# A change to a kernel

A Trainium2 kernel in raw Bass. Each change is traced through the code before it is run; then its result is given, and at the end why.

## The inputs

From the reference program:

~~~python
kernel_name = 'mk_seq_postln_d2_jaxref_r4_d88a14'
~~~

The reference program's inputs, by name, type and shape:

~~~text
L0_attn_x: float32 [4, 2048, 256]
L0_attn_Wq: float32 [256, 256]
L0_attn_bq: float32 [256]
L0_attn_Wk: float32 [256, 256]
L0_attn_bk: float32 [256]
L0_attn_Wv: float32 [256, 256]
L0_attn_bv: float32 [256]
L0_attn_Wo: float32 [256, 256]
L0_attn_bo: float32 [256]
L0_attn_orf: float32 [64, 16]
L0_ffn_w_gate: float32 [704, 256]
L0_ffn_w_up: float32 [704, 256]
L0_ffn_w_down: float32 [256, 704]
L1_attn_wq: float32 [256, 256]
L1_attn_wk_a: float32 [64, 256]
L1_attn_wk_b: float32 [256, 64]
L1_attn_wv_a: float32 [64, 256]
L1_attn_wv_b: float32 [256, 64]
L1_attn_wo: float32 [256, 256]
L1_ffn_w_router: float32 [256, 8]
L1_ffn_wi: float32 [8, 256, 1024]
L1_ffn_wo: float32 [8, 1024, 256]
~~~

## The kernel

This version passes the check below. Parts that the changes do not touch are left out, as marked.

~~~python
from collections import Counter
from contextlib import ExitStack
from itertools import chain
import numpy as np
import concourse.bass as bass
from concourse import mybir
F32 = mybir.dt.float32
BF16 = mybir.dt.bfloat16
I32 = mybir.dt.int32
U32 = mybir.dt.uint32
ALU = mybir.AluOpType
ACT = mybir.ActivationFunctionType
AX = mybir.AxisListType.X
P = 128
NT = 64
D = 256
# ... lines 17 to 29 left out
def keys_order(b):
# ... lines 31 to 33 left out
    for C in range(4 * b, 4 * b + 4):
# ... lines 35 to 42 left out
    yield [("kv", 16 * b + 14)]
    yield [("kv", 16 * b + 15), ("kvs", b)]
    yield [("kvt", b)]
def queries_order(b, chunks, way):
    stats = None
    for c in chunks:
# ... lines 49 to 59 stand in the diff
        stats = C
    yield []
    yield [("ap0", C)]
def beside_queries(plan, b, keys, weights):
    behind = {"q": (0, 2), "nq": (2,), "pq": (0, 1, 0, 1), "num": (0, 2), "o": (0, 1)}
    for units in queries_order(b, range(4), 0):
        plan += units + next(weights, [])
        for name, C in (u[:2] for u in units if u[0] in behind):
# ... lines 68 to 173 left out
def make_plan():
    plan, prepared, ready, rows, bg = [], set(), set(), set(), []
# ... lines 176 to 209 left out
        units = next(mx, None)
        if units:
            plan.extend(units)
            rows.update(u[1:] for u in units if u[0] == "R2")
# ... lines 214 to 219 stand in the diff
        beside_queries(plan, b, k, w)
        together(plan, k)
        if b == 1:
            together(plan, w)
            plan.extend(("rl", C) for C in range(8, CH))
    together(plan, queries_order(3, (0, 2), 0), queries_order(3, (1, 3), 1), chain(inputs_order(0), inputs_order(1)))
    plan.append(("phase1",))
# ... lines 227 to 234 left out
    for T in range(-1, NT + 7):
# ... lines 236 to 259 left out
        if T in (6, 8, 10, 12):
# ... lines 261 to 325 left out
        for stages in (("ob", "oc"), ("od",), ("oe",), ("og",)):
# ... lines 327 to 348 left out
        self.eng, self.seen = eng, {}
    def wait_ge(self, sem, value):
        if self.seen.get(sem.name, 0) < value:
            self.eng.wait_ge(sem, value)
            self.seen[sem.name] = value
A_STAGES = ("S", "R1", "pt", "pa", "px", "pp", "pv")
D_STAGES = ("M", "fo", "r6", "r8", "im")
def program(nc, t, ctx):
    plan = make_plan()
    at, a_no, d_no = {}, {}, {}
    before = {s: {} for s in ("num", "o", "wt")}
# ... lines 360 to 362 left out
        at[step] = times[step[0]]
# ... lines 364 to 369 left out
    def sem(name):
        return ctx.enter_context(nc.semaphore(name))
# ... lines 372 to 374 left out
    bank = lambda i, n=1: ps[:, 512 * i:512 * (i + n)]
# ... lines 376 to 407 left out
    WT = {n: take(f"W{n}T", [P, 2, 256]) for n in "qkvo"}
    bqk = {n: take(f"b{n}", [P, 2]) for n in "qk"}
    bvo = {n: take(f"b{n}", [P, 256]) for n in "vo"}
    Wblk = take("Wblk", [P, 512])
    n8 = take("n8", [P, 8])
    nq = take("nq", [P, 2, 96])
# ... lines 414 to 421 left out
    va = [take(f"va{i}", [P, 4, 16, 32]) for i in range(2)]
    ns = [take(f"ns{i}", [P, 4, 16]) for i in range(2)]
    phi = [take(f"phi{i}", [P, 1024]) for i in range(3)]
    phq = [take(f"phq{i}", [P, 4, 512]) for i in range(2)]
    rB = take("rB", [P, 512])
# ... lines 427 to 429 left out
    aT = [take(f"aT{i}", [P, 2, 512]) for i in range(2)]
# ... lines 431 to 554 left out
    for e, o in enumerate((0, 8192, 24576, stack_at, 4096, 12288, 16384, 28672)):
        top[0] = o
        wi.append(take(f"wi_e{e}", [P, 2, 1024]))
        wo.append(take(f"wo_e{e}", [P, 8, 256]))
    eo = [dram(f"eo{g}", (SLOTS + 1, D)) for g in range(2)]
    x1d = dram("x1d", (8192, D))
    x2d = dram("x2d", (8192, D))
    qd = dram("qd", (4, 6, 256, 2048), BF16)
    kd = dram("kd", (4, 6, 256, 2048), BF16)
    vdr = dram("vdr", (4, 16, 4, P, P))
    rd = dram("rd", (4, 512))
    (pe_k, pe_v, pe_kn, pe_phi, pe_kv, pe_kvt, pe_q, pe_nq, pe_pq, pe_den, pe_num, pe_o, pe_wt, pe_tt, pe_up,
     pe_dn, pe_fold, pe_A, pe_D, pe_V, pe_xt, pe_eu, pe_ed) = (sem(n) for n in (
# ... lines 568 to 580 stand in the diff
     pool_ps, pool_R2, pool_at) = (sem(n) for n in (
        "pool_setup", "pool_res", "pool_k2", "pool_phi", "pool_q", "pool_pq", "pool_eps",
        "pool_eps1", "pool_rstd", "pool_shift", "dve_wr", "pool_qx", "pool_ps", "pool_R2", "pool_at"))
    (ld_ident, ld_k, ld_v, ld_n, ld_orf, ld_q, ld_o, ld_selq, ld_w, ld_l1, ld_l2, ld_xc, ld_eb, ld_route, ld_rows, ld_at, ld_pk, ld_den) = (
        sem(n) for n in ("ld_ident", "ld_k", "ld_v", "ld_n", "ld_orf", "ld_q", "ld_o", "ld_selq", "ld_w", "ld_l1",
                         "ld_l2", "ld_xc", "ld_eb", "ld_route", "ld_rows", "ld_at", "ld_pk", "ld_den"))
    st_clear, st_x1, st_x2, st_parts, st_rd = (sem(n) for n in ("st_clear", "st_x1", "st_x2", "st_parts", "st_rd"))
    ld_x = [sem(f"ld_x{i}") for i in range(8)]
    ld_xk, ld_xq, ld_qk, ld_gp = (
        [sem(f"{n}{i}") for i in range(2)]
        for n in ("ld_xk", "ld_xq", "ld_qk", "ld_gp"))
    st_vst = [sem(f"st_vst{i}") for i in range(3)]
    ld_qm = [sem(f"ld_qm{i}") for i in range(4)]
    ld_we = [sem(f"ld_we{i}") for i in range(8)]
    ld_gx, st_of, st_fin, pool_of, dve_iv, pe_yt, act_yt = (
        sem(n) for n in ("ld_gx", "st_of", "st_fin", "pool_of", "dve_iv", "pe_yt", "act_yt"))
    st_er = [sem(f"st_er{i}") for i in range(6)]
# ... lines 598 to 617 left out
    v_bank = lambda C, g: bank(5 + g if C < 4 else 0)
    def tensor_program(eng):
        w = Once(eng)
        def mm(out, a, b, start=True, stop=True, skip=False):
            return eng.matmul(out, a, b, start=start, stop=stop, skip_group_check=skip)
        def tr(out, a, n=P):
            return eng.transpose(out, a, ident[0:n, 0:n])
        def k(C, ht):
# ... lines 626 to 628 left out
            if C < 4:
                if ht and C:
                    w.wait_ge(act_kn, at["kn", C - 1])
# ... lines 632 to 635 left out
            elif C % 4:
                w.wait_ge(act_kn, at["kn", C - 1])
            else:
                w.wait_ge(dve_kvt, C // 4)
            mm(o, WT["k"][:, 0, ht * P:(ht + 1) * P], xk[i][:, 0, :], True, False)
# ... lines 641 to 652 stand in the diff
                for k in range(2):
                    d = mm(v_bank(C, g)[:, 256 * j:256 * j + 256], xk[i][:, k, (2 * g + j) * P:(2 * g + j + 1) * P], WT["v"][:, k, :], k == 0, k == 1)
            d.then_inc(pe_v, 1)
        def kn(C):
# ... lines 657 to 663 stand in the diff
            d.then_inc(pe_kn, 1)
        def phi_(n):
            C, j = divmod(n, 4)
            w.wait_ge(act_k, at["k", C, 1])
            w.wait_ge(dve_setup, 4)
            if n:
                w.wait_ge(dve_phi, n)
            for ht in range(2):
                d = mm(bank(1 + ht), kT[C % 2][:, ht, j * P:(j + 1) * P], Wblk)
            d.then_inc(pe_phi, 1)
# ... lines 674 to 680 stand in the diff
            for G in range(4):
                for k in range(4):
                    h = 8 * (G // 2) + 2 * k + G % 2
# ... lines 684 to 689 stand in the diff
            w.wait_ge(act_kn, at["kn", 4 * b + 3])
            tr(bank(0)[:, 0:P], kvS[:, 0:P])
            tr(bank(0)[:, P:2 * P], kvS[:, P:2 * P]).then_inc(pe_kvt, 1)
        def wt(m, a):
# ... lines 694 to 700 stand in the diff
                if m == 2:
                    d = tr(bank(7)[0:n, kt * P:(kt + 1) * P], wxn[:, kt * 704 + a * P:kt * 704 + a * P + n])
                else:
                    d = tr(bank(7)[:, kt * P:kt * P + n], wxn[0:n, a * 256 + kt * P:a * 256 + (kt + 1) * P], n)
            d.then_inc(pe_wt, 1)
        def q(C, ht):
            i, b4 = C % 2, way_of(C)["banks"][0]
# ... lines 708 to 711 left out
            elif former(C) is not None:
                w.wait_ge(dve_o, at["o", former(C), 1])
            elif C:
                w.wait_ge(dve_kvt, 4)
# ... lines 716 to 718 left out
            mm(bank(b4), WT["q"][:, 1, ht * P:(ht + 1) * P], xq_[i][:, 1, :], False, True).then_inc(pe_q, 1)
        def nq_(C):
            b4 = way_of(C)["banks"][0]
# ... lines 722 to 724 left out
            mm(bank(b4)[0:96, :], nq[:, 0, :], way_of(C)["q2"][:, 0, :], True, False)
            mm(bank(b4)[0:96, :], nq[:, 1, :], way_of(C)["q2"][:, 1, :], False, True).then_inc(pe_nq, 1)
        def pq(C, ht, g):
            i, (b4, b5, b7) = C % 2, way_of(C)["banks"]
# ... lines 729 to 735 stand in the diff
                w.wait_ge(act_pq, at["pq", former(C), 1, 1])
            else:
                w.wait_ge(dve_phi, 64 if C else 0)
            for k in range(2):
                p = 2 * g + k
                mm(bank(b5 + k), Wblk[:, P * p:P * p + P], qT[i][:, ht, :], True, False)
            w.wait_ge(dve_nq, 3 * at["nq", C])
            w.wait_ge(pool_setup, 6)
            for k in range(2):
                d = mm(bank(b5 + k), selq[0:96, 4 * ht + 2 * g + k, :], way_of(C)["stk"][0:96, :], False, True)
            d.then_inc(pe_pq, 1)
        def num(C, ht):
            b4, b5, b7 = way_of(C)["banks"]
            phq = way_of(C)["phq"]
            V, Dn = kvV[C // 4 % 2], kvD[C // 4 % 2]
# ... lines 751 to 768 stand in the diff
                d = mm(bank(b4)[32 * k:32 * k + 32, :], V[:, 4 * ht + k, :], phq[ht][:, k, :])
            d.then_inc(pe_num, 1)
# ... lines 771 to 777 stand in the diff
            for j in range(2):
                for k in range(2):
                    T = 2 * g + j
                    d = mm(bank(bb)[:, 256 * j:256 * j + 256], aT[C % 2][:, k, T * P:(T + 1) * P], WT["o"][:, k, :], k == 0, k == 1)
            d.then_inc(pe_o, 1)
        def phase1():
            w.wait_ge(dve_o, 32)
            w.wait_ge(act_wt, 18)
        def fold(i):
# ... lines 787 to 791 left out
            elif i == 1:
                w.wait_ge(act_fold, 1)
                for o in range(2):
                    d = mm(bank(6)[0:64, P * o:P * o + P], wkb[:, o, :], rot[:, o, :])
            elif i == 2:
                w.wait_ge(ld_l2, 64)
                w.wait_ge(dve_vst, 4)
                w.wait_ge(act_fold, 2)
# ... lines 800 to 854 left out
        def for_act(*step):
            w.wait_ge(act_A, max(0, a_no[step] - (1 if beside_ffn(step) else 3)))
# ... lines 857 to 860 left out
        def pt(b, c, k):
# ... lines 862 to 864 left out
            else:
                w.wait_ge(act_norm, c + 1)
                w.wait_ge(act_fold, 3)
# ... lines 868 to 872 left out
        def pa(b, c):
            w.wait_ge(act_A, a_of("pt", b, c, 1))
# ... lines 875 to 877 left out
            mm(o, wkaT[:, 1, :], x2T[:, 1, :], False, True).then_inc(pe_A, 1)
        def px(b, c):
            w.wait_ge(act_A, a_of("pt", b, c, 1))
# ... lines 881 to 886 left out
        def pp(b, c, qk, ht):
            w.wait_ge(act_fold, 2)
# ... lines 889 to 892 left out
            else:
                w.wait_ge(act_A, a_of("pa", b, c))
                d = mm(o, wkR[0:64, ht * P:(ht + 1) * P], lat[0:64, :])
            d.then_inc(pe_A, 1)
        def pv(b, c, j):
            w.wait_ge(act_A, a_of("pa", b, c))
            o = for_act("pv", b, c, j)
            mm(o[:, 0:256], lat[64:128, j * P:(j + 1) * P], wvb[64:128, :]).then_inc(pe_A, 1)
# ... lines 901 to 912 left out
        def S(n, st, i):
# ... lines 914 to 918 left out
            mm(o, KS[0:98, s, kt * P:(kt + 1) * P], QS[0:98, s, qc * 512:(qc + 1) * 512]).then_inc(pe_A, 1)
        def V(n, st):
            x = at["V", n, st]
            qc, kt = divmod(st, 16)
            w.wait_ge(act_A, a_of("S", n, st, 3))
            if kt == 0 and at["c1", n, qc] > 1:
                w.wait_ge(act_Ob, at["c1", n, qc] - 1)
# ... lines 926 to 928 left out
        def fo(T):
            b, q4 = T // 16, T // 4 % 4
            w.wait_ge(ld_at, 64 * at["og", 4 * b + 3, q4])
            w.wait_ge(act_fold, 3)
# ... lines 933 to 936 left out
        def r6(g):
# ... lines 938 to 940 left out
            mm(o, trib[:, P:2 * P], M.rearrange("p a b c -> p (a b c)")).then_inc(pe_D, 1)
        def r8(g):
            o = for_dve("r8", g)
            mm(o, trib[:, 0:P], M.rearrange("p a b c -> p (a b c)")).then_inc(pe_D, 1)
        def phase3():
            w.wait_ge(act_Ob, 64)
            w.wait_ge(act_A, a_no["phase3",])
# ... lines 948 to 954 left out
        def xt(g, b):
            w.wait_ge(ld_gx, 160 * (g + 1))
            if at["xt", g, b] > 1:
                w.wait_ge(act_xt, at["xt", g, b] - 1)
# ... lines 959 to 961 left out
        def eu(g, e, n):
            i, fs, x = e % 2, ((0, 1, 2), (3, 4, 5), (6, 7))[n], at["eu", g, e, n]
            w.wait_ge(act_xt, at["xt", g, (160 * e + 159) // P])
            w.wait_ge(ld_we[e], 32)
            if x > 3:
                w.wait_ge(act_eu, x - 3)
# ... lines 968 to 973 left out
        def ed(g, e):
            w.wait_ge(act_eu, at["eu", g, e, 2])
            if at["ed", g, e] > 1:
                w.wait_ge(act_ed, at["ed", g, e] - 1)
            for k in range(2):
                for f in range(8):
                    d = mm(bank(4)[:, 160 * k:160 * k + 160], wo[e][:, f, k * P:(k + 1) * P], h3[e % 2][:, f, :], f == 0, f == 7)
            d.then_inc(pe_ed, 1)
        def yt(g, b):
            x = 10 * g + b
            w.wait_ge(act_ed, 8 * g + (P * b + P - 1) // 160 + 1)
            w.wait_ge(act_yt, x)
            c = P * (b % 5)
# ... lines 987 to 993 stand in the diff
        for step in plan:
            if step[0] in stages:
                stages[step[0]](*step[1:])
    def scalar_program(eng):
        w = Once(eng)
        def copy(out, a):
            return eng.activation(out, a, ACT.Copy, bias=0.0, scale=1.0)
        def k(C, ht):
            w.wait_ge(pe_k, at["k", C, ht])
            w.wait_ge(ld_k, 32)
# ... lines 1004 to 1009 stand in the diff
                w.wait_ge(dve_phi, 4 * (C - 1))
            copy(flat(ns[C % 2]), k_bank(C, 1)[:, 0:64]).then_inc(act_kn, 1)
        def phi_(n):
            w.wait_ge(dve_phi, n + 1)
            eng.activation(phi[n % 3], phi[n % 3], ACT.Exp, bias=0.0, scale=1.0).then_inc(act_phi, 1)
        def kvs(b):
            w.wait_ge(pe_kv, 16 * (b + 1))
            w.wait_ge(pe_kvt, b)
            copy(kvS, bank(3)[:, 0:256]).then_inc(act_kvs, 1)
        def magnitude(c, xn):
            return eng.activation(c, xn, ACT.Abs, bias=0.0, scale=RAISE)
        def wa(m):
# ... lines 1022 to 1024 left out
        def xa(G):
# ... lines 1026 to 1028 left out
        def ha(p):
            w.wait_ge(dve_qh, QH * p + 5)
            magnitude(hc, hn[p % 2]).then_inc(act_ha, 1)
        def wt(m, a):
            w.wait_ge(pe_wt, at["wt", m, a])
# ... lines 1034 to 1039 left out
        def q(C, ht):
            b4 = way_of(C)["banks"][0]
            w.wait_ge(pe_q, at["q", C, ht])
            w.wait_ge(ld_q, 32)
            if C > 1:
                w.wait_ge(pe_num, at["num", C - 2, 1])
            eng.activation(qT[C % 2][:, ht, :], bank(b4), ACT.Identity, bias=bqk["q"][:, ht:ht + 1], scale=1.0).then_inc(act_q, 1)
        def nq_(C):
            b4 = way_of(C)["banks"][0]
            w.wait_ge(pe_nq, at["nq", C])
            if former(C) is not None:
                w.wait_ge(pe_num, at["num", former(C), 1])
            else:
                w.wait_ge(pe_kv, 64 if C else 0)
            copy(way_of(C)["stk"][0:96, :], bank(b4)[0:96, :]).then_inc(act_nq, 1)
        def pq(C, ht, g):
            b5 = way_of(C)["banks"][1]
            w.wait_ge(pe_pq, at["pq", C, ht, g])
            if former(C) is not None:
                w.wait_ge(pe_num, at["num", former(C), ht])
            elif C:
                w.wait_ge(pe_kv, 64)
# ... lines 1062 to 1064 left out
        def fold(i):
            w.wait_ge(pe_fold, i + 1)
            if i == 0:
                copy(flat(wqR), bank(6)).then_inc(act_fold, 1)
            elif i == 1:
                copy(wkR[0:64, :], bank(6)[0:64, 0:256]).then_inc(act_fold, 1)
            elif i == 3:
                copy(wo1[:, :, 256:264], bank(6)[:, 0:16].rearrange("p (a b) -> p a b", a=2)).then_inc(act_fold, 1)
# ... lines 1073 to 1109 left out
        def pt(b, c, k):
# ... lines 1111 to 1113 left out
            copy(x2T[:, k, :], o).then_inc(act_A, 1)
        def pa(b, c):
# ... lines 1116 to 1118 left out
            copy(lat, o).then_inc(act_A, 1)
        def px(b, c):
            o = from_pe("px", b, c)
            T0 = 16 * b + 4 * c
            copy(L[:, T0:T0 + 4, :].rearrange("p a b -> p (a b)"), o[:, 0:32]).then_inc(act_A, 1)
        def pp(b, c, qk, ht):
            w.wait_ge(pool_ps, 4 * (at["ps", b, c, qk] - 1))
            o = from_pe("pp", b, c, qk, ht)
            copy(pres[:, ht, :], o).then_inc(act_A, 1)
        def pv(b, c, j):
# ... lines 1129 to 1132 left out
            copy(vst[i][:, :, 0:16], o[:, 0:256].rearrange("p (a b) -> p a b", a=16)).then_inc(act_A, 1)
        def R1(n, qc):
            w.wait_ge(ld_rows, 128 * (at["R1", n, qc] - 1))
            o = from_pe("R1", n, qc)
            copy(mres[0:16, :], o[0:16, 0:P]).then_inc(act_A, 1)
        def S(n, st, i):
# ... lines 1139 to 1142 left out
            eng.activation(Pb[(u - 1) % 9], o, ACT.Exp, bias=0.0, scale=0.25).then_inc(act_A, 1)
        def c1(n, qc):
# ... lines 1145 to 1147 left out
            copy(Ob, bank(3)).then_inc(act_Ob, 1)
        def r2(g):
            w.wait_ge(dve_r1, g + 1)
            eng.activation(pr, tmp, ACT.Exp, bias=0.0, scale=1.0).then_inc(act_r2, 1)
        def xt(g, b):
# ... lines 1153 to 1160 left out
            copy(xT[:, :, c:c + P], bank(0)[:, 0:256].rearrange("p (k t) -> p k t", k=2)).then_inc(act_xt, 1)
        def eu(g, e, n):
# ... lines 1163 to 1166 left out
            eng.activation(flat(h3[i][:, fs[0]:fs[1], :]), bank(1 + (x - 1) % 3)[:, 0:160 * (fs[1] - fs[0])], ACT.Relu,
                           bias=0.0, scale=1.0).then_inc(act_eu, 1)
        def ed(g, e):
# ... lines 1170 to 1174 left out
            copy(yT[:, :, c:c + 160], bank(4)[:, 0:320].rearrange("p (k t) -> p k t", k=2)).then_inc(act_ed, 1)
        def yt(g, b):
            x = 10 * g + b
            w.wait_ge(pe_yt, x + 1)
            if x > 5:
# ... lines 1180 to 1186 stand in the diff
        for step in plan:
            if step[0] in stages:
                stages[step[0]](*step[1:])
    def vector_program(eng):
# ... lines 1191 to 1193 left out
        def quant(x, n, sc, rs, xn, own, made):
            eng.tensor_reduce(rs, blk(x), AX, ALU.max, apply_absolute_value=True).then_inc(own, 1)
            w.wait_ge(own, made + 1)
            eng.tensor_scalar(sc, rs, 1.0 / 6.0, 1e-12, ALU.mult, ALU.max).then_inc(own, 1)
            w.wait_ge(own, made + 2)
            eng.reciprocal(rs, sc).then_inc(own, 1)
            w.wait_ge(own, made + 3)
            eng.tensor_scalar(rs, rs, -(1.0 - 2.0 ** -24), None, ALU.mult).then_inc(own, 1)
            w.wait_ge(own, made + 4)
            eng.tensor_tensor(blk(xn), blk(x), wide(rs, n // 16, 16), ALU.mult).then_inc(own, 1)
        def norm_stats(x, step, tiles=4):
# ... lines 1205 to 1208 left out
            d.then_inc(dve_bn, 1)
            w.wait_ge(dve_bn, n)
            for j in range(tiles):
                d = eng.bn_aggr(mv[:, i, j, :], stat[:, i % 4, j, :])
            d.then_inc(dve_ag, 1)
        def norm_apply(x, of, tiles=4):
# ... lines 1215 to 1218 left out
            d.then_inc(dve_norm, 1)
        def setup():
            eng.memset(Wblk, 0.0).then_inc(dve_setup, 1)
            for v in va:
                eng.memset(v, 1.0).then_inc(dve_setup, 1)
            w.wait_ge(ld_orf, 128)
            eng.tensor_scalar(Wblk, Wblk, 0.5, None, ALU.mult).then_inc(dve_setup, 1)
            eng.memset(W[:, 1280:1536], 0.0).then_inc(dve_setup, 1)
        def wq(m):
# ... lines 1228 to 1230 left out
        def wb(m, i):
            w.wait_ge(act_wq, m + 1)
            w.wait_ge(dve_wr, 3 * m + i)
            if i == 0:
                d = eng.scalar_tensor_tensor(out=wxn, in0=wc, scalar=LEAST, in1=wxn, op0=ALU.max, op1=ALU.add)
            elif i == 1:
                d = eng.scalar_tensor_tensor(out=wxn, in0=wc, scalar=LEAST, in1=wxn, op0=ALU.max, op1=ALU.subtract)
# ... lines 1238 to 1253 stand in the diff
            w.wait_ge(act_kn, C + 1)
            if n > 2:
                w.wait_ge(pe_kv, n - 2)
            eng.tensor_tensor(phi[n % 3].rearrange("p (a b) -> p a b", a=16), bank(1, 2).rearrange("p (a b) -> p a b", a=16),
                              wide(ns[C % 2][:, j, :], 16, 64), ALU.add).then_inc(dve_phi, 1)
        def kvt(b):
            w.wait_ge(pe_kvt, b + 1)
            w.wait_ge(pool_setup, 5)
            if b > 1:
                w.wait_ge(pe_num, at["num", 4 * b - 5, 1])
            V, Dn = kvV[b % 2], kvD[b % 2]
            kv = bank(0)[:, 0:256].rearrange("p (a b) -> p a b", a=8)
# ... lines 1266 to 1268 left out
            eng.tensor_copy(Dn[64:128, :, 16:32], kv[64:128, :, 16:32]).then_inc(dve_kvt, 1)
        def nq_(C):
            f, b4, x = way_of(C), way_of(C)["banks"][0], 3 * at["nq", C]
            stk, m2, sr = f["stk"], f["m2"], f["sr"]
            w.wait_ge(act_nq, at["nq", C])
            if C == 13:
                w.wait_ge(pe_kv, 64)
            eng.tensor_tensor(sr[0:96, :], bank(b4)[0:96, :], stk[0:96, :], ALU.subtract).then_inc(dve_nq, 1)
            w.wait_ge(dve_nq, x - 2)
            eng.tensor_copy(stk[32:64, :], sr[32:64, :])
            eng.tensor_copy(m2[64:96, :], sr[64:96, :]).then_inc(dve_nq, 1)
            w.wait_ge(dve_nq, x - 1)
            eng.tensor_tensor(stk[64:96, :], sr[64:96, :], m2[64:96, :], ALU.subtract).then_inc(dve_nq, 1)
        def num(C, ht):
# ... lines 1283 to 1295 stand in the diff
            w.wait_ge(pool_res, C + 1)
            x = X[:, 4 * C + 2 * g:4 * C + 2 * g + 2, :]
            eng.tensor_tensor(x, bank(bb).rearrange("p (a b) -> p a b", a=2), x, ALU.add).then_inc(dve_o, 1)
        def st0(C):
            w.wait_ge(dve_o, at["o", C, 1])
            norm_stats(X[:, 4 * C:4 * C + 4, :], ("st0", C))
        def ap0(C):
            norm_apply(X[:, 4 * C:4 * C + 4, :], ("st0", C))
        def fold(i):
            if i == 0:
                w.wait_ge(pe_o, 32)
                for v in vst:
                    eng.memset(v, 1.0).then_inc(dve_vst, 1)
                eng.memset(lat[:, 0:P], 1.0 / D).then_inc(dve_vst, 1)
# ... lines 1310 to 1313 left out
        def qx(G):
            i = G % 2
            w.wait_ge(dve_norm, norm_at["ap0", G])
            if G < 2:
                w.wait_ge(pe_v, 32)
# ... lines 1319 to 1325 left out
        def up(T):
# ... lines 1327 to 1331 left out
            eng.tensor_tensor(hh[p % 2][:, 704 * b:704 * b + 704].rearrange("p (a b) -> p a b", a=2),
                              bank(2, 2).rearrange("p (a b) -> p a b", a=2)[:, :, 0:352],
                              sg[b].rearrange("p (a b) -> p a b", a=2), ALU.mult).then_inc(dve_up, 1)
# ... lines 1335 to 1341 left out
        def qb(p):
# ... lines 1343 to 1345 left out
            eng.scalar_tensor_tensor(out=hn[i], in0=hc, scalar=LEAST, in1=hn[i], op0=ALU.max, op1=ALU.add).then_inc(dve_qh, 1)
        def qc(p):
# ... lines 1348 to 1351 left out
            eng.tensor_tensor(blk(hn[i]), blk(hn[i]), wide(hs[i][0], 88, 16), ALU.mult).then_inc(dve_rh, 1)
        def da(T):
            w.wait_ge(pe_dn, T + 1)
            eng.tensor_tensor(X[:, T, :], bank(7)[:, 0:256], X[:, T, :], ALU.add).then_inc(dve_da, 1)
# ... lines 1356 to 1375 left out
        def ob(n, qc):
            x = at["ob", n, qc]
            w.wait_ge(ld_pk, 16 * x)
            eng.reciprocal(pk, pk).then_inc(dve_den, 1)
        def fo(T):
            w.wait_ge(ld_eb, 16 * (T // 4 + 1))
            o = from_pe("fo", T)
            w.wait_ge(act_A, a_of("px", T // 16, T // 4 % 4))
            eng.tensor_tensor(eb[:, T % 4, :], o[:, 0:256], eb[:, T % 4, :], ALU.add)
            eng.tensor_tensor(L[:, T, :], o[:, 256:264], L[:, T, :], ALU.add).then_inc(dve_D, 1)
# ... lines 1386 to 1443 left out
        def r8(g):
            o = from_pe("r8", g)
            w.wait_ge(dve_route, made[0])
            eng.tensor_tensor(pos, o, inc, ALU.add).then_inc(dve_D, 1)
# ... lines 1448 to 1477 left out
        def iv(g, j):
# ... lines 1479 to 1483 left out
            eng.tensor_tensor(mvt[j % 2], Bk[:, ks, :].unsqueeze(2).to_broadcast([P, 8, 5, 10]),
                              K5.rearrange("p k t c -> p (k t) c")[:, ks, :].unsqueeze(3).to_broadcast([P, 8, 5, 10]), ALU.mult).then_inc(dve_iv, 1)
        def im(g, j):
            o = from_pe("im", g, j)[:, 0:50].rearrange("p (a b) -> p a b", a=5)
            if j:
                w.wait_ge(dve_D, d_of("im", g, j - 1))
                eng.tensor_tensor(acc, o, acc, ALU.add).then_inc(dve_D, 1)
# ... lines 1491 to 1503 left out
        def yw(g, b):
# ... lines 1505 to 1508 left out
            eng.scalar_tensor_tensor(out=z, in0=er[:, (10 * g + b) % 6, :], scalar=gt[g][:, 0, b:b + 1], in1=z,
                                     op0=ALU.mult, op1=ALU.add).then_inc(dve_mix, 1)
        def yp(g, f):
# ... lines 1512 to 1514 left out
            for j in range(5):
                d = eng.scalar_tensor_tensor(out=z[:, j, :], in0=y[:, j, :], scalar=gt[g][:, 1, 5 * f + j:5 * f + j + 1], in1=z[:, j, :],
                                             op0=ALU.mult, op1=ALU.add)
            d.then_inc(dve_mix, 1)
            w.wait_ge(dve_mix, mix_at["yp", g, f])
# ... lines 1520 to 1526 stand in the diff
                  "yn": yn}
        for step in plan:
            if step[0] in stages:
                stages[step[0]](*step[1:])
    def pool_program(eng):
        w = Once(eng)
        def setup():
            eng.memset(nhalf, -0.5).then_inc(pool_setup, 1)
            for v in kvV + kvD:
                eng.memset(v, 0.0).then_inc(pool_setup, 1)
            w.wait_ge(ld_selq, 16)
            eng.tensor_copy(flat(selq[0:96]), flat(phq[0][0:96, 0:2, :])).then_inc(pool_setup, 1)
# ... lines 1539 to 1545 stand in the diff
            w.wait_ge(pe_kn, C - 1 if C > 1 else 0)
            x = kT[C % 2][:, ht, :]
            eng.tensor_tensor(k2[C % 2][:, ht, :], x, x, ALU.mult).then_inc(pool_k2, 1)
        def phi_(n):
            w.wait_ge(act_phi, n + 1)
            eng.tensor_scalar(phi[n % 3], phi[n % 3], 1e-6, 0.125, ALU.add, ALU.mult).then_inc(pool_phi, 1)
        def q(C, ht):
            w.wait_ge(act_q, at["q", C, ht])
            if former(C) is not None:
                w.wait_ge(pe_nq, at["nq", former(C)])
# ... lines 1556 to 1558 left out
            eng.tensor_tensor(way_of(C)["q2"][:, ht, :], x, x, ALU.mult).then_inc(pool_q, 1)
        def pq(C, ht, g):
            x = way_of(C)["phq"][ht][:, 2 * g:2 * g + 2, :]
            w.wait_ge(act_pq, at["pq", C, ht, g])
            eng.tensor_scalar(x, x, 1e-6, 0.125, ALU.add, ALU.mult).then_inc(pool_pq, 1)
        def stats(*step):
            n = stats_at[step]
            i = (n - 1) % 8
            w.wait_ge(dve_ag, n)
            w.wait_ge(pool_setup, 1)
            k = 5 if step[0] == "yp" else 4
            eng.tensor_scalar(vpe[:, i, 0:k], mv[:, i, 0:k, 1], EPS_LN, None, ALU.add).then_inc(pool_eps, 1)
            w.wait_ge(pool_eps, n)
            eng.tensor_tensor(rstd[:, i, 0:k], vpe[:, i, 0:k], nhalf[:, 0:k], ALU.pow).then_inc(pool_rstd, 1)
        def oe(n, qc):
            w.wait_ge(act_Ob, at["c1", n, qc])
            w.wait_ge(ld_den, 16 * at["oe", n, qc])
            eng.tensor_tensor(den, Ob, den, ALU.mult).then_inc(pool_at, 1)
        def st0(C):
            stats("st0", C)
        def st1(T0):
            i = (stats_at["st1", T0] - 1) % 8
            stats("st1", T0)
            eng.tensor_scalar(shift[:, i, :], mv[:, i, 0:4, 0], -1.0, None, ALU.mult).then_inc(pool_eps1, 1)
            w.wait_ge(pool_eps1, T0 // 4 + 1)
            w.wait_ge(pool_rstd, stats_at["st1", T0])
            eng.tensor_tensor(shift[:, i, :], shift[:, i, :], rstd[:, i, 0:4], ALU.mult).then_inc(pool_shift, 1)
# ... lines 1586 to 1589 left out
        def of(T0):
# ... lines 1591 to 1593 left out
            eng.tensor_tensor(c, mv[:, i, 0:4, 1], rstd[:, i, 0:4], ALU.mult).then_inc(pool_of, 1)
            w.wait_ge(pool_of, x + 1)
            eng.tensor_tensor(c, c, rstd[:, i, 0:4], ALU.mult).then_inc(pool_of, 1)
            w.wait_ge(pool_of, x + 2)
            eng.tensor_scalar(c, c, EPS_LN, None, ALU.add).then_inc(pool_of, 1)
# ... lines 1599 to 1624 left out
        def ps(b, c, qk):
            x = at["ps", b, c, qk]
            w.wait_ge(st_parts, 96 * (x - 1))
            w.wait_ge(act_A, a_of("pp", b, c, qk, 1))
# ... lines 1629 to 1635 left out
        def R2(n, qc):
            x = 3 * at["R2", n, qc]
            w.wait_ge(act_A, a_of("R1", n, qc))
# ... lines 1639 to 1671 left out
        def ys(g, f):
            w.wait_ge(dve_norm, norm_at["yn", g, f])
# ... lines 1674 to 1678 left out
        stages = {"setup": setup, "res": res, "k": k, "phi": phi_, "q": q, "pq": pq, "st0": st0, "st1": st1, "st2": st2,
                  "yp": yp, "of": of, "xb": xb, "phase2": phase2, "ps": ps, "oe": oe, "R2": R2, "gx": gx,
                  "gp": gp, "ys": ys}
        for step in plan:
            if step[0] in stages:
                stages[step[0]](*step[1:])
    def sync_program(eng):
        w = Once(eng)
        load = eng.dma_start
        rows = lambda d, T0: d[P * T0:P * T0 + 512, :].rearrange("(a p) d -> p a d", p=P)
        def fetch(C, buf, s):
            load(flat(buf), t["xT"][C, :, :]).then_inc(s, 16)
        def setup():
            load(bqk["k"], t["bk"]).then_inc(ld_k, 16)
            load(flat(WT["k"]), t["WkT"]).then_inc(ld_k, 16)
            fetch(0, xk[0], ld_xk[0])
            load(flat(WT["v"]), t["WvT"]).then_inc(ld_v, 16)
            load(bvo["v"], t["bv"]).then_inc(ld_v, 16)
            w.wait_ge(dve_setup, 1)
            for h in range(8):
                load(Wblk[16 * h:16 * h + 16, 64 * h:64 * h + 64], t["orfT"]).then_inc(ld_orf, 16)
            load(n8, t["n8"]).then_inc(ld_n, 16)
            load(flat(nq), t["nq"]).then_inc(ld_n, 16)
            fetch(1, xk[1], ld_xk[1])
            load(ident, t["ident"]).then_inc(ld_ident, 16)
            load(flat(WT["q"]), t["WqT"]).then_inc(ld_q, 16)
            load(flat(WT["o"]), t["WoT"]).then_inc(ld_o, 16)
            load(bqk["q"], t["bq"]).then_inc(ld_q, 16)
            load(bvo["o"], t["bo"]).then_inc(ld_o, 16)
            load(flat(phq[0][0:96, 0:2, :]), t["selq"]).then_inc(ld_selq, 16)
            fetch(0, xq_[0], ld_xq[0])
            fetch(1, xq_[1], ld_xq[1])
        def rl(C):
            if C == 8:
                w.wait_ge(pe_wt, 18)
            load(X[:, 4 * C:4 * C + 4, :], rows(t["x"], 4 * C)).then_inc(ld_x[C % 8], 16)
        def w0():
            w.wait_ge(dve_setup, 5)
# ... lines 1717 to 1728 left out
        def v(C, g):
            if g and C + 2 < CH:
                w.wait_ge(pe_v, at["v", C, 1])
                fetch(C + 2, xk[C % 2], ld_xk[C % 2])
        def fq(C):
# ... lines 1734 to 1736 left out
        def phase1():
            w.wait_ge(pe_o, 32)
# ... lines 1739 to 1762 left out
        def pv(b, c, j):
            i = (at["pv", b, c, j] - 1) % 3
            w.wait_ge(act_A, a_of("pv", b, c, j))
# ... lines 1766 to 1793 left out
        def oa(n, qc):
            x = at["oa", n, qc]
            w.wait_ge(act_Ob, x)
# ... lines 1797 to 1822 left out
        def ap2(T0):
            w.wait_ge(dve_norm, norm_at["ap2", T0])
# ... lines 1825 to 1855 left out
        stages = {"setup": setup, "rl": rl, "w0": w0, "wl": wl, "v": v, "fq": fq, "phase1": phase1, "ap1": ap1, "phase2": phase2,
# ... lines 1857 to 1872 left out
def layout(inputs):
    f = lambda a: np.ascontiguousarray(np.asarray(a))
    x = np.asarray(inputs["L0_attn_x"]).reshape(8192, D)
    a = {"x": f(x), "xT": f(x.reshape(CH, 512, 2, P).transpose(0, 3, 2, 1).reshape(CH, P, 1024))}
    kt = lambda w, n: f(np.asarray(w).T.reshape(-1, P, n).transpose(1, 0, 2).reshape(P, -1))
    for n in "qkvo":
# ... lines 1879 to 1886 stand in the diff
    a["wd"] = f(inputs["L0_ffn_w_down"])
    a["wq1"] = f(np.asarray(inputs["L1_attn_wq"]).reshape(2, P, D).transpose(1, 0, 2).reshape(P, -1))
    a["wkvaT"] = kt(np.concatenate([np.asarray(inputs["L1_attn_wk_a"]), np.asarray(inputs["L1_attn_wv_a"])], 0), P)
    a["wkb"] = f(np.asarray(inputs["L1_attn_wk_b"]).reshape(2, P, 64).transpose(1, 0, 2).reshape(P, -1))
    a["wvbT"] = f(np.asarray(inputs["L1_attn_wv_b"]).T)
    a["wo1T"] = kt(inputs["L1_attn_wo"], D)
    a["wo1"] = f(np.asarray(inputs["L1_attn_wo"]).reshape(2, P, D).transpose(1, 0, 2).reshape(P, -1))
    a["wr"] = f(np.asarray(inputs["L1_ffn_w_router"]).reshape(2, P, 8).transpose(1, 0, 2).reshape(P, 16))
    a["wi"] = f(np.asarray(inputs["L1_ffn_wi"]).reshape(8, 2, P, 1024).transpose(0, 2, 1, 3).reshape(8, P, 2048))
    a["wo2"] = f(np.asarray(inputs["L1_ffn_wo"]).reshape(8, 8, P, D).transpose(0, 2, 1, 3).reshape(8, P, 2048))
    n8, nq, sq = np.zeros((P, 8), np.float32), np.zeros((P, 2, 96), np.float32), np.zeros((96, 8, 2, 64), np.float32)
# ... lines 1898 to 1944 left out
~~~

## The check

Each version is built for the chip and then run in the instruction-level simulator with its race detector on. The run must end, and the outputs must be finite and agree with the reference within bounds. A version can fail by a data race, a semaphore race, a deadlock, NaN or inf, wrong values, a read of memory that it has not written, or a refusal by the build. The simulator fills memory that was never written with NaN and refuses most reads of bytes that still belong to an earlier tile. The race detector takes semaphore waits and drains, with what follows from them, as order. Queue order serves between TensorE's matmuls and transposes, except in the row-tile case below; on another engine it does not order a compute instruction's write after an earlier compute instruction's read, whatever the distance. It also counts as data races, when nothing orders them, two engines on one PSUM bank and 32-partition quadrant, reads included; two matmuls from different row tiles of one tiling mode into one bank and quadrant; and two Pool instructions in which different Q7 cores both read or both write the same 16 partitions, the cores being counted from each operand's start partition. A wait on an engine's compute instruction covers its earlier compute instructions. Most reads of SBUF or PSUM bytes last written under another tensor's name are refused, padding included.

## Change 1, to the kernel above

~~~diff
--- before.py
+++ after.py
@@ -49,11 +49,11 @@
         C = 4 * b + c
         for ht in range(2):
             yield [("q", C, ht)]
-        yield [("fq", C), ("nq", C), ("res", C)]
+        yield [("fq", C), ("nq", C)]
         for ht in range(2):
             for g in range(2):
                 yield [("pq", C, ht, g)]
-            yield [("num", C, ht)] + ([("ap0", stats)] if stats is not None and ht == 0 else [])
+            yield [("num", C, ht)] + ([("res", C)] if ht else [("ap0", stats)] if stats is not None else [])
         yield []
         for g in range(2):
             yield [("o", C, g)] + ([("st0", C)] if g else [])
@@ -214,6 +214,7 @@
     plan.append(("setup",))
     w = weights_order()
     together(plan, keys_order(0))
+    plan.append(("bo",))
     plan.append(("w0",))
     for b in range(3):
         k = keys_order(b + 1)
@@ -568,13 +569,13 @@
         "pe_k", "pe_v", "pe_kn", "pe_phi", "pe_kv", "pe_kvt", "pe_q", "pe_nq", "pe_pq", "pe_den", "pe_num", "pe_o",
         "pe_wt", "pe_tt", "pe_up", "pe_dn", "pe_fold", "pe_A", "pe_D", "pe_V", "pe_xt", "pe_eu", "pe_ed"))
     (act_k, act_kn, act_phi, act_kvs, act_q, act_nq, act_pq, act_wq, act_wt, act_xa, act_ha, act_tt, act_up, act_norm, act_fold, act_A,
-     act_Ob, act_r2, act_xt, act_eu, act_ed) = (sem(n) for n in (
+     act_Ob, act_r2, act_xt, act_eu, act_ed, act_v, pe_bo) = (sem(n) for n in (
         "act_k", "act_kn", "act_phi", "act_kvs", "act_q", "act_nq", "act_pq", "act_wq", "act_wt", "act_xa", "act_ha", "act_tt", "act_up", "act_norm",
-        "act_fold", "act_A", "act_Ob", "act_r2", "act_xt", "act_eu", "act_ed"))
-    (dve_setup, dve_v, dve_phi, dve_kvt, dve_nq, dve_rec, dve_at, dve_o, dve_bn, dve_ag, dve_norm,
+        "act_fold", "act_A", "act_Ob", "act_r2", "act_xt", "act_eu", "act_ed", "act_v", "pe_bo"))
+    (dve_setup, dve_phi, dve_kvt, dve_nq, dve_rec, dve_at, dve_o, dve_bn, dve_ag, dve_norm,
      dve_wq, dve_qx, dve_qh, dve_rh, dve_up, dve_da, dve_D, dve_mx, dve_den, dve_vst, pool_ones, dve_tri,
      dve_route, dve_r1, dve_rM, dve_slots, dve_mix) = (sem(n) for n in (
-        "dve_setup", "dve_v", "dve_phi", "dve_kvt", "dve_nq", "dve_rec", "dve_at", "dve_o",
+        "dve_setup", "dve_phi", "dve_kvt", "dve_nq", "dve_rec", "dve_at", "dve_o",
         "dve_bn", "dve_ag", "dve_norm", "dve_wq", "dve_qx", "dve_qh", "dve_rh", "dve_up", "dve_da", "dve_D", "dve_mx",
         "dve_den", "dve_vst", "pool_ones", "dve_tri", "dve_route", "dve_r1", "dve_rM", "dve_slots", "dve_mix"))
     (pool_setup, pool_res, pool_k2, pool_phi, pool_q, pool_pq, pool_eps, pool_eps1, pool_rstd, pool_shift, dve_wr, pool_qx,
@@ -641,12 +642,12 @@
             mm(o, WT["k"][:, 1, ht * P:(ht + 1) * P], xk[i][:, 1, :], False, True).then_inc(pe_k, 1)
         def v(C, g):
             i = C % 2
-            w.wait_ge(ld_v, 32)
+            w.wait_ge(ld_v, 16)
             if C < 4:
                 if C:
-                    w.wait_ge(dve_v, at["v", C - 1, g])
+                    w.wait_ge(act_v, at["v", C - 1, g])
             elif g:
-                w.wait_ge(dve_v, at["v", C, 0])
+                w.wait_ge(act_v, at["v", C, 0])
             else:
                 w.wait_ge(act_k, at["k", C, 1])
             for j in (0, 1):
@@ -657,7 +658,7 @@
             w.wait_ge(pool_k2, at["k", C, 1])
             w.wait_ge(ld_n, 32)
             if C >= 4:
-                w.wait_ge(dve_v, at["v", C, 1])
+                w.wait_ge(act_v, at["v", C, 1])
             for j in range(4):
                 for ht in range(2):
                     d = mm(k_bank(C, 1)[:, 16 * j + 8 * ht:16 * j + 8 * ht + 8], k2[C % 2][:, ht, j * P:(j + 1) * P], n8)
@@ -674,7 +675,7 @@
         def kv(n):
             C, j = divmod(n, 4)
             w.wait_ge(pool_phi, n + 1)
-            w.wait_ge(dve_v, at["v", C, 1])
+            w.wait_ge(act_v, at["v", C, 1])
             first = n % 16 == 0
             if first and n:
                 w.wait_ge(act_kvs, n // 16)
@@ -684,6 +685,12 @@
                     d = mm(bank(3)[32 * k:32 * k + 32, 64 * G:64 * G + 64], va[C % 2][:, j, h, :], phi[n % 3][:, 64 * h:64 * h + 64],
                            first and G == 0, False, True)
             d.then_inc(pe_kv, 1)
+        def bo():
+            w.wait_ge(ld_v, 32)
+            w.wait_ge(ld_o, 32)
+            for k in range(2):
+                d = mm(bank(7)[:, 0:256], bvo["v"][:, k * P:(k + 1) * P], WT["o"][:, k, :], k == 0, k == 1)
+            d.then_inc(pe_bo, 1)
         def kvt(b):
             w.wait_ge(act_kvs, b + 1)
             w.wait_ge(ld_ident, 16)
@@ -694,7 +701,8 @@
             w.wait_ge(dve_wr, 3 * (m + 1))
             w.wait_ge(ld_ident, 16)
             w.wait_ge(act_wt, at["wt", m, a] - 1)
-            w.wait_ge(dve_rec, before["num"]["wt", m, a])
+            w.wait_ge(dve_rec, 2 * before["num"]["wt", m, a])
+            w.wait_ge(dve_setup, 6)
             w.wait_ge(dve_o, before["o"]["wt", m, a])
             n = 64 if a == 5 else P
             for kt in range(2):
@@ -729,7 +737,7 @@
             w.wait_ge(act_q, at["q", C, 1])
             w.wait_ge(dve_setup, 4)
             if C == 0:
-                w.wait_ge(dve_v, at["v", 3, 1])
+                w.wait_ge(act_v, at["v", 3, 1])
             if ht or g:
                 w.wait_ge(act_pq, at["pq", C, (2 * ht + g - 1) // 2, (g + 1) % 2])
             elif former(C) is not None:
@@ -751,18 +759,19 @@
             w.wait_ge(pool_pq, at["pq", C, ht, 1])
             w.wait_ge(dve_kvt, C // 4 + 1)
             if ht:
-                w.wait_ge(dve_rec, at["num", C, 0])
+                w.wait_ge(dve_rec, 2 * at["num", C, 0])
             elif former(C) is not None:
                 w.wait_ge(dve_o, at["o", former(C), 0])
             else:
                 w.wait_ge(act_kvs, 4 if C else 0)
             if b7 == 7:
                 w.wait_ge(act_wt, before["wt"]["num", C, ht])
+                w.wait_ge(dve_setup, 6)
             for k in range(4):
                 d = mm(bank(b7)[32 * k:32 * k + 32, :], Dn[:, 4 * ht + k, :], phq[ht][:, k, :])
             d.then_inc(pe_den, 1)
             if ht:
-                w.wait_ge(dve_at, at["num", C, 0])
+                w.wait_ge(dve_at, 2 * at["num", C, 0])
             else:
                 w.wait_ge(dve_nq, 3 * at["nq", C])
             for k in range(4):
@@ -771,7 +780,7 @@
         def o(C, g):
             b4, b5, b7 = way_of(C)["banks"]
             bb = (b7, b4)[g]
-            w.wait_ge(dve_at, at["num", C, 1])
+            w.wait_ge(dve_at, 2 * at["num", C, 1] - 1 + g)
             w.wait_ge(ld_o, 32)
             if bb == 7:
                 w.wait_ge(act_wt, before["wt"]["o", C, g])
@@ -987,7 +996,7 @@
             for k in range(2):
                 d = tr(bank(5)[:, P * k:P * k + P], yT[:, k, c:c + P])
             d.then_inc(pe_yt, 1)
-        stages = {"k": k, "v": v, "kn": kn, "phi": phi_, "kv": kv, "kvt": kvt, "wt": wt, "q": q, "nq": nq_, "pq": pq, "num": num,
+        stages = {"k": k, "v": v, "kn": kn, "phi": phi_, "kv": kv, "bo": bo, "kvt": kvt, "wt": wt, "q": q, "nq": nq_, "pq": pq, "num": num,
                   "o": o, "phase1": phase1, "fold": fold, "tt": tt, "up": up, "dn": dn, "phase2": phase2, "pt": pt, "pa": pa, "px": px,
                   "pp": pp, "pv": pv, "M": M_, "R1": R1, "S": S, "V": V, "fo": fo,
                   "r6": r6, "r8": r8, "im": im, "phase3": phase3, "xt": xt, "eu": eu, "ed": ed, "yt": yt}
@@ -1004,6 +1013,13 @@
             if C > 1:
                 w.wait_ge(pe_phi, 4 * (C - 1))
             eng.activation(kT[C % 2][:, ht, :], k_bank(C, ht), ACT.Identity, bias=bqk["k"][:, ht:ht + 1], scale=1.0).then_inc(act_k, 1)
+        def v(C, g):
+            w.wait_ge(pe_v, at["v", C, g])
+            w.wait_ge(dve_setup, 3)
+            if C > 1:
+                w.wait_ge(pe_kv, 4 * (C - 1))
+            copy(va[C % 2][:, 2 * g:2 * g + 2, :, 0:16].rearrange("p j h d -> p (j h) d"),
+                 v_bank(C, g).rearrange("p (a b) -> p a b", b=16)).then_inc(act_v, 1)
         def kn(C):
             w.wait_ge(pe_kn, C + 1)
             if C > 1:
@@ -1180,7 +1196,7 @@
                 w.wait_ge(st_er[x % 6], 16 * (x // 6))
                 w.wait_ge(dve_mix, mix_at["yw", *divmod(x - 6, 10)])
             copy(er[:, x % 6, :], bank(5)[:, 0:256]).then_inc(act_yt, 1)
-        stages = {"k": k, "kn": kn, "phi": phi_, "kvs": kvs, "wa": wa, "xa": xa, "ha": ha, "wt": wt, "q": q, "nq": nq_, "pq": pq,
+        stages = {"k": k, "v": v, "kn": kn, "phi": phi_, "kvs": kvs, "wa": wa, "xa": xa, "ha": ha, "wt": wt, "q": q, "nq": nq_, "pq": pq,
                   "fold": fold, "tt": tt,
                   "up": up, "ap1": ap1, "phase2b": phase2b, "pt": pt, "pa": pa, "px": px, "pp": pp, "pv": pv, "R1": R1, "S": S,
                   "c1": c1, "r2": r2, "xt": xt, "eu": eu, "ed": ed, "yt": yt}
@@ -1238,16 +1254,9 @@
             else:
                 d = eng.tensor_tensor(blk(wxn), blk(wxn), wide(wsc, 96, 16), ALU.mult)
             d.then_inc(dve_wr, 1)
-        def v(C, g):
-            w.wait_ge(pe_v, at["v", C, g])
-            w.wait_ge(ld_v, 32)
-            w.wait_ge(dve_setup, 3)
-            if C > 1:
-                w.wait_ge(pe_kv, 4 * (C - 1))
-            for j in (0, 1):
-                d = eng.tensor_tensor(va[C % 2][:, 2 * g + j, :, 0:16], v_bank(C, g)[:, 256 * j:256 * j + 256].rearrange("p (a b) -> p a b", a=16),
-                                      bvo["v"].rearrange("p (a b) -> p a b", a=16), ALU.add)
-            d.then_inc(dve_v, 1)
+        def bo():
+            w.wait_ge(pe_bo, 1)
+            eng.tensor_tensor(bvo["o"], bank(7)[:, 0:256], bvo["o"], ALU.add).then_inc(dve_setup, 1)
         def phi_(n):
             C, j = divmod(n, 4)
             w.wait_ge(pe_phi, n + 1)
@@ -1283,13 +1292,15 @@
             f, (b4, b5, b7) = way_of(C), way_of(C)["banks"]
             x = at["num", C, ht]
             w.wait_ge(pe_den, x)
-            w.wait_ge(dve_at, x - 1)
-            eng.reciprocal(f["rB"], bank(b7)).then_inc(dve_rec, 1)
-            w.wait_ge(dve_rec, x)
-            w.wait_ge(pe_num, x)
+            w.wait_ge(dve_at, 2 * (x - 1))
             if C > 1:
                 w.wait_ge(pe_o, at["o", C - 2, 1])
-            eng.tensor_tensor(aT[C % 2][:, ht, :], bank(b4), f["rB"], ALU.mult).then_inc(dve_at, 1)
+            for i in range(2):
+                c = slice(256 * i, 256 * i + 256)
+                eng.reciprocal(f["rB"][:, c], bank(b7)[:, c]).then_inc(dve_rec, 1)
+                w.wait_ge(dve_rec, 2 * x - 1 + i)
+                w.wait_ge(pe_num, x)
+                eng.tensor_tensor(aT[C % 2][:, ht, c], bank(b4)[:, c], f["rB"][:, c], ALU.mult).then_inc(dve_at, 1)
         def o(C, g):
             bb = (way_of(C)["banks"][2], way_of(C)["banks"][0])[g]
             w.wait_ge(pe_o, at["o", C, g])
@@ -1520,7 +1531,7 @@
             norm_stats(z, ("yp", g, f), 5)
         def yn(g, f):
             norm_apply(xr[g][:, 5 * f:5 * f + 5, :], ("yp", g, f), 5)
-        stages = {"setup": setup, "wq": wq, "wb": wb, "v": v, "phi": phi_, "kvt": kvt, "nq": nq_, "num": num, "o": o, "st0": st0,
+        stages = {"setup": setup, "wq": wq, "wb": wb, "bo": bo, "phi": phi_, "kvt": kvt, "nq": nq_, "num": num, "o": o, "st0": st0,
                   "ap0": ap0, "fold": fold, "qx": qx, "up": up, "qa": qa, "qb": qb, "qc": qc, "da": da, "st1": st1,
                   "phase2b": phase2b, "MR": MR, "mx": mx, "ob": ob, "fo": fo, "st2": st2, "ap2": ap2, "r0": r0, "r1": r1,
                   "r3": r3, "r4": r4, "r5": r5, "r6": r6, "r7": r7, "r8": r8, "r9": r9, "r10": r10, "iv": iv, "im": im, "it": it, "yw": yw, "yp": yp,
@@ -1539,7 +1550,7 @@
         def res(C):
             x = X[:, 4 * C:4 * C + 4, :]
             w.wait_ge(ld_x[C % 8], 16 * (C // 8 + 1))
-            w.wait_ge(ld_o, 32)
+            w.wait_ge(dve_setup, 6)
             eng.tensor_tensor(x, x, bvo["o"].unsqueeze(1).to_broadcast([P, 4, D]), ALU.add).then_inc(pool_res, 1)
         def k(C, ht):
             w.wait_ge(act_k, at["k", C, ht])
@@ -1879,8 +1890,8 @@
         a[f"W{n}T"] = kt(inputs[f"L0_attn_W{n}"], D)
     for n in "qk":
         a[f"b{n}"] = f(np.asarray(inputs[f"L0_attn_b{n}"]).reshape(2, P).T)
-    for n in "vo":
-        a[f"b{n}"] = f(np.broadcast_to(np.asarray(inputs[f"L0_attn_b{n}"]).reshape(1, D), (P, D)))
+    a["bo"] = f(np.broadcast_to(np.asarray(inputs["L0_attn_bo"]).reshape(1, D), (P, D)))
+    a["bv"] = f(np.repeat(np.asarray(inputs["L0_attn_bv"]).reshape(2, P).T, P, axis=1))
     a["orfT"] = f(np.asarray(inputs["L0_attn_orf"]).T)
     a["wg"] = f(inputs["L0_ffn_w_gate"])
     a["wu"] = f(inputs["L0_ffn_w_up"])
~~~

### Trace

1. Hunks in order.
 - `queries_order`: `res` moves from beside `nq` to after `num(C,1)`.
 - `make_plan`: a `("bo",)` step after `keys_order(0)`.
 - Semaphores: `act_v` and `pe_bo` added, `dve_v` dropped.
 - PE `v`, `kn`, `kv`, `pq`: `dve_v` becomes `act_v`; `ld_v` 32 becomes 16 in `v`.
 - PE `bo`: two matmuls into bank 7.
 - PE `wt`, `num`: `dve_rec` and `dve_at` counts double, with a `dve_setup` 6 wait for bank 7.
 - PE `o`: waits `dve_at` at `2x - 1 + g`.
 - ACT `v`: copies PSUM to `va`.
 - DVE `v` removed; `bo` adds bank 7 into `bvo["o"]`.
 - DVE `num`: split into two 256-column halves.
 - Pool `res`: waits `dve_setup` 6.
 - Host: `bv` has a new [P,256] layout.

2. `res` move. DVE `o` waits `w.wait_ge(pool_res, C + 1)`, so the increments must come in order of C. In the last `together`, C = 12 and 13 yield alike, and then 14 and 15; if the rounds are equal the order holds, though the body of `together` is left out. `res(C)` still precedes `o(C,0)` in each generator, and its own waits are `ld_x` and `dve_setup` only. The move closes.

3. Arithmetic of `bo`. Host `bv` puts bv[128k+p] in every column of block k, so `bvo["v"][:, k*P:(k+1)*P]` is a [128,128] stationary operand with equal columns. The product with `WT["o"][:, k, :]`, accumulated over k, gives bv·WoT in every output row. Normalised attention adds bv unchanged, since den sums the same weights over the ones columns of `va`. So the fold is algebraically right.

4. Bank 7 before `bo`. Could `k_bank` for C < 4 use bank 7 and still be under read? Its definition is left out. PE `kvt(0)`, the last key step before `bo`, waits `act_kn` at `kn(3)`. That covers the earlier ACT reads of k. `kv` waits `act_v` at (3,1), which covers the v banks. Either placement is closed.

5. Bank 7 after `bo`, and `bvo["o"]`. `dve_setup` counts one for Wblk, two for `va`, one for the scale and one for W: 5. DVE `bo` makes 6. `wt` and `num` with `b7 == 7` wait for 6 before writing bank 7, and `res` waits for 6 before reading `bvo["o"]`. The DMA into `bvo["o"]` is ordered by PE's `ld_o` 32 and then `pe_bo`. DVE `tensor_tensor` takes one PSUM input, which the Trainium skill's page on PSUM allows. `ld_v` 32 and `ld_o` 32 come from sync's `setup`, whose only printed wait is `dve_setup` 1, so no hang appears here.

6. ACT `v`. C = 0 waits `pe_v` and `dve_setup` 3, then writes columns 0:16 of each head; the ones in 16:32 remain. For C = 2 it waits `pe_kv` 4, which means chunk 0's reads of `va[0]` are done. For C = 15 it waits 56, which covers chunk 13. `v_bank` is 512 columns viewed as (32,16), and the destination is 2x16 heads by 16, so the shapes agree. Could ACT block itself? kv(4C-5) needs ACT `phi` of that index. The old DVE `v`, at the same plan position, likewise needed DVE `phi` of that index to have come first, and each step has one plan position for all engines. No new cycle is seen.

7. DVE `num`, first trip x = 1: `pe_den` 1, `dve_at` 0. The instruction order is:
 - reciprocal of columns 0:256 of bank b7, `dve_rec` 1;
 - multiply of the first half, `dve_at` 1;
 - reciprocal of columns 256:512 of bank b7, `dve_rec` 2;
 - multiply of the second half, `dve_at` 2.

 Each wait is `2 * x - 1 + i`, giving 1 and 2, which matches. At x = 32 the values are 63 and 64. The second reciprocal is issued after the first multiply.

8. PE `num(C,1)` waits `dve_rec` at `2 * at["num", C, 0]`, so both reciprocals of ht = 0 are done before den is rewritten. It waits `dve_at` at twice that index before b4 is rewritten. Both close. `wt` waits `2 * before["num"]`, so it also covers both reciprocals.

9. PE `o(C,g)`: `w.wait_ge(dve_at, 2 * at["num", C, 1] - 1 + g)`, with `bb = (b7, b4)[g]`. For g = 0 the wait is 2x-1 and the output is bank b7. Is the aT operand ready? T = 0 and 1 read columns 0:256 of aT, which is the first half of ht = 1; ht = 0 was complete earlier. The operand is fine.

 Is bank b7 free? By step 7, `dve_at` 2x-1 is the first multiply, and `eng.reciprocal(f["rB"][:, c], bank(b7)[:, c])` for i = 1 comes after it. `o(C,0)` writes `bank(bb)[:, 256 * j:256 * j + 256]` for j = 0 and 1, all 128 partitions. So PE may write the columns 256:512 that the second reciprocal still has to read. Even the j = 0 matmul hits the same bank and quadrants, which the PSUM page calls a collision whatever the columns.

10. Does another wait order them? `o` has only `ld_o` and `act_wt` besides. An intervening PE wait on a later DVE instruction could cover the reciprocal, for instance `phi` waiting `dve_phi` beside the keys, or `wt` waiting `dve_rec`. In block 3 no keys remain, and the weights were exhausted by `together(plan, w)` at b = 1.

 There, if the two ways interleave evenly, num(12,0), num(13,0), num(12,1), num(13,1) take x = 25 to 28. PE's latest `dve_rec` wait, in num(13,1), is 2·26 = 52. `o(12,0)` waits `dve_at` 2·27-1 = 53; the second reciprocal for num(12,1) raises `dve_rec` to 54, which no printed PE wait before `o(12,0)` asks for. `o(13,0)` waits 55 and its second reciprocal gives `dve_rec` 56, likewise unwaited by PE. The `inputs_order` steps are left out and might add cover in places, but the later C = 14 and 15 repeat the pattern.

11. `o(C,1)` waits 2x, the second multiply, and writes b4, read by both multiplies. It is closed. The DVE `o(C,g)` evacuation waits `pe_o`, which closes the reads of bank b7 and b4 after the matmuls.

12. Weighing. The v move, the bias fold, the doubled counts in `num` and `wt`, and `bo`'s use of bank 7 all close. The one fault is `o(C,0)`: its relaxed count of 2x-1 frees the aT half but not bank b7, whose second half the next reciprocal still reads. The detector orders by semaphores, so the missing edge counts whatever the timing, unless unseen steps cover every instance. The forecast is a data race, a PSUM bank conflict between TensorE and VectorE.

Verdict before the run: it fails with a data race (chance of passing: 7 in 100).

### Result

The version failed with a semaphore race.

~~~text
SemaphoreRace: PE (I-59) waits for semaphore $190 ld_v >= 16, which can be met by SP (I-46765) (incremented it to 16) and also by SP (I-46766) (incremented it to 32): on hardware the wait may pass after either.
~~~

## Trying a fix

The message puts the wait `ld_v >= 16` on PE, and the two increments, to 16 and to 32, on SP. Sync's `setup` issues two loads on `ld_v`: `WT["v"]`, then `bvo["v"]`, 16 each. Each DMA's parts finish independently and no wait separates the two, so a count of 16 may hold parts of both and does not prove that `WT["v"]` has landed. The change set this off by lowering the wait in PE `v` from 32 to 16. Counting both loads repairs it; 32 does so without a new semaphore, and PE `bo` already asks for 32. The other printed waits on semaphores with two loads in sync's `setup`, `ld_k`, `ld_n`, `ld_q` and `ld_o`, ask for 32. Separately, step 9 found `o(C,0)` writing bank `b7` before the second `reciprocal` has read it. A wait for `dve_rec` at `2 * at["num", C, 1]` closes that, while `dve_at` at 2x-1 frees only the first half of `aT`.

~~~diff
--- before.py
+++ after.py
@@ -643,5 +643,5 @@
         def v(C, g):
             i = C % 2
-            w.wait_ge(ld_v, 16)
+            w.wait_ge(ld_v, 32)
             if C < 4:
                 if C:
@@ -782,4 +782,5 @@
             bb = (b7, b4)[g]
             w.wait_ge(dve_at, 2 * at["num", C, 1] - 1 + g)
+            w.wait_ge(dve_rec, 2 * at["num", C, 1])
             w.wait_ge(ld_o, 32)
             if bb == 7:
~~~

At 32 both loads on `ld_v` are counted, so no subset can meet the wait early. The `dve_rec` wait puts both reciprocals of `num(C,1)` before `o(C,0)` writes bank `b7`, while the second multiply touches only `b4` and the other half of `aT`. Neither wait can block, as the second reciprocal needs nothing from `o(C,0)`. The remaining risk is in left-out lines: the bank of `bo`, or the later `res` against the reloads on `ld_x`. Chance of passing: 80 in 100.

The patched version passed the check.

The run confirms that the version with both waits passes; it was not run on a chip. The `ld_v` wait cures the reported fault but gives up `v` starting before the bias load it no longer reads. The `dve_rec` wait was not tested alone; it keeps only the overlap with the second multiply, and for g = 1 it adds nothing. The forecast's "touches only `b4` and the other half of `aT`" is wrong: that multiply also reads `f["rB"][:, c]`.

## Why change 1 failed

The deciding rule, from the message, is that a wait must not be satisfiable by different unordered increments. The Trainium skill's DMA page adds that DMAs in flight on one semaphore can fill the count before the earlier has landed. Before the change, PE `v` waited for 32.

The second fault, not shown by a run alone, rests on the check's rule that two engines on one bank and quadrant need an order. The earlier kernel had it: one whole `reciprocal` came before the only `dve_at` increment.

A chip can be harmed by the first: the bias load's engine completions can bring the count to the lowered value while `WT["v"]` is partly stale, and the matmul reads it.

The trace in hindsight. Step 1 noted "`ld_v` 32 becomes 16 in `v`", but no later step traced it; step 5 took up only `bo`'s wait and asked whether it could hang. The two adjacent `.then_inc(ld_v, 16)` lines in sync's `setup` were printed and decided the run.

Steps 9 and 10 named a different fault. Their counts 52, 53 and 54 recount correctly and the printed lines support the missing order, but the run stopped earlier, and the patched version mended both together, so no run shows that fault by itself. Step 12's "The one fault" was false, since the `ld_v` wait stood before it, and so was its statement that the v move closes, since the lowered wait in PE `v` is part of that move.

To carry over. When a change lowers a wait on a DMA semaphore, list every load that increments it: a wait below the full count of loads in flight does not say which one landed. A load that the wait does not count is safe when it is ordered after the wait, or after the increments that the wait counts.
